# When the ACT queue issues the spill of each finished edge-code group, and the `spilled` semaphore

A Trainium2 kernel in raw Bass, reviewed for correctness before it was run.

## The reference

~~~python
import numpy as np
import jax
import jax.numpy as jnp
def _softmax(x, axis=-1):
    return jax.nn.softmax(x, axis=axis)
def _gelu(x):
    return jax.nn.gelu(x, approximate=True)
def _silu(x):
    return jax.nn.silu(x)
def _sigmoid(x):
    return jax.nn.sigmoid(x)
def _layernorm(x, axis=-1, eps=1e-05):
    m = jnp.mean(x, axis=axis, keepdims=True)
    v = jnp.var(x, axis=axis, keepdims=True)
    return (x - m) / jnp.sqrt(v + eps)
def _scatter_add(tgt, idx, src, axis=0):
    return tgt.at[idx].add(src)
def _segment_sum(src, seg, n):
    return jax.ops.segment_sum(src, seg, n)
kernel_name = 'mk_adj_ffn_d1_adj_r2_529861'
def setup_inputs(seed: int=0):
    np.random.seed(seed)
    _w = jnp.asarray
    def _rec_inputs():
        import jax
        import jax.numpy as jnp
        _gk = jax.random.key(seed)
        x = -0.0005207 + 1.001 * jax.random.normal(jax.random.fold_in(_gk, 1), (4096, 128), jnp.float32)
        _a = jax.random.bernoulli(jax.random.fold_in(_gk, 2), 0.00390625, (4096, 4096))
        _a = jnp.logical_or(_a, jnp.eye(4096, dtype=bool))
        _af = _a.astype(jnp.float32)
        adj = _af
        return (x, adj)
    x, adj = _rec_inputs()
    def _L0_gnn_setup():
        import jax, jax.numpy as jnp
        import numpy as np
        N = 4096
        F = 128
        NEG_INF = -9000000000000000.0
        ALPHA = 0.2
        THRESH = 1e-06
        key = jax.random.key(seed)
        k1, k2, k3, k4 = jax.random.split(key, 4)
        x = jax.random.normal(k1, (N, F), jnp.float32)
        h0 = jax.random.normal(k2, (N, F), jnp.float32)
        limit = float(np.sqrt(6.0 / (2 * F + 1)) * 1.414)
        a = jax.random.uniform(k3, (2 * F, 1), jnp.float32, -limit, limit)
        temp = jnp.zeros((5,), jnp.float32)
        adj = jax.random.bernoulli(k4, 0.005, (N, N)).astype(jnp.float32)
        adj = jnp.maximum(adj, jnp.eye(N, dtype=jnp.float32))
        return {'x': x, 'h0': h0, 'a': a, 'temp': temp, 'adj': adj, 'l': 1}
    _L0_gnn_all = _L0_gnn_setup()
    _L0_gnn_in = {k: v for k, v in _L0_gnn_all.items() if k in ('h0', 'a', 'temp')}
    del _L0_gnn_all
    def _L0_ffn_setup():
        import jax, jax.numpy as jnp
        import numpy as np
        D_MODEL = 128
        D_STATE = 64
        D_CONV = 4
        EXPAND = 2
        HEADDIM = 64
        D_INNER = EXPAND * D_MODEL
        NHEADS = D_INNER // HEADDIM
        CONV_DIM = D_INNER + 2 * D_STATE
        D_IN_PROJ = 2 * D_INNER + 2 * D_STATE + NHEADS
        CHUNK = 128
        EPS = 1e-05
        def segsum(a):
            T = a.shape[-1]
            cs = jnp.cumsum(a, axis=-1)
            ss = cs[..., :, None] - cs[..., None, :]
            mask = jnp.tril(jnp.ones((T, T), dtype=bool))
            return jnp.where(mask, ss, -jnp.inf)
        def mamba2_block(x, W_in, conv_w, conv_b, dt_bias, A_log, D, norm_w, W_out, W_lin, b_lin):
            Bsz, L, _ = x.shape
            zxbcdt = x @ W_in
            z, xBC, dt = jnp.split(zxbcdt, [D_INNER, D_INNER + CONV_DIM], axis=-1)
            xp = jnp.pad(xBC, ((0, 0), (D_CONV - 1, 0), (0, 0)))
            conv = conv_b + sum((xp[:, k:k + L, :] * conv_w[:, k] for k in range(D_CONV)))
            xBC = jax.nn.silu(conv)
            xh, Bmat, Cmat = jnp.split(xBC, [D_INNER, D_INNER + D_STATE], axis=-1)
            dt = jax.nn.softplus(dt + dt_bias)
            A = -jnp.exp(A_log)
            nc = L // CHUNK
            xh = xh.reshape(Bsz, nc, CHUNK, NHEADS, HEADDIM)
            Bc = Bmat.reshape(Bsz, nc, CHUNK, D_STATE)
            Cc = Cmat.reshape(Bsz, nc, CHUNK, D_STATE)
            dtc = dt.reshape(Bsz, nc, CHUNK, NHEADS)
            dA = jnp.einsum('bclh,h->bhcl', dtc, A)
            A_cum = jnp.cumsum(dA, axis=-1)
            Lmat = jnp.exp(segsum(dA))
            xdt = xh * dtc[..., None]
            Y_diag = jnp.einsum('bcln,bcsn,bhcls,bcshp->bclhp', Cc, Bc, Lmat, xdt)
            decay_states = jnp.exp(A_cum[..., -1:] - A_cum)
            states = jnp.einsum('bcln,bhcl,bclhp->bchpn', Bc, decay_states, xdt)
            chunk_decay = jnp.exp(A_cum[..., -1])
            def step(h, inp):
                s, d = inp
                return (h * d[..., None, None] + s, h)
            _, prevs = jax.lax.scan(step, jnp.zeros_like(states[:, 0]), (jnp.moveaxis(states, 1, 0), jnp.moveaxis(chunk_decay, 2, 0)))
            prevs = jnp.moveaxis(prevs, 0, 1)
            Y_off = jnp.einsum('bcln,bchpn,bhcl->bclhp', Cc, prevs, jnp.exp(A_cum))
            Y = (Y_diag + Y_off + xh * D[:, None]).reshape(Bsz, L, D_INNER)
            Y = Y * jax.nn.silu(z)
            Y = Y * jax.lax.rsqrt(jnp.mean(Y * Y, axis=-1, keepdims=True) + EPS) * norm_w
            out = Y @ W_out
            return out @ W_lin + b_lin
        key = jax.random.key(seed)
        ks = jax.random.split(key, 12)
        B, L = (8, 2048)
        def gauss(k, shape, scale):
            return jax.random.normal(k, shape, dtype=jnp.float32) * scale
        return {'x': gauss(ks[0], (B, L, D_MODEL), 1.0), 'W_in': gauss(ks[1], (D_MODEL, D_IN_PROJ), D_MODEL ** (-0.5)), 'conv_w': gauss(ks[2], (CONV_DIM, D_CONV), 0.3), 'conv_b': gauss(ks[3], (CONV_DIM,), 0.1), 'dt_bias': jax.random.uniform(ks[4], (NHEADS,), minval=-4.0, maxval=-1.0), 'A_log': jnp.log(jax.random.uniform(ks[5], (NHEADS,), minval=1.0, maxval=16.0)), 'D': jnp.ones((NHEADS,), jnp.float32), 'norm_w': jnp.ones((D_INNER,), jnp.float32), 'W_out': gauss(ks[6], (D_INNER, D_MODEL), D_INNER ** (-0.5)), 'W_lin': gauss(ks[7], (D_MODEL, D_MODEL), D_MODEL ** (-0.5)), 'b_lin': jnp.zeros((D_MODEL,), jnp.float32)}
    _L0_ffn_all = _L0_ffn_setup()
    _L0_ffn_in = {k: v for k, v in _L0_ffn_all.items() if k in ('W_in', 'conv_w', 'conv_b', 'dt_bias', 'A_log', 'D', 'norm_w', 'W_out', 'W_lin', 'b_lin')}
    del _L0_ffn_all
    return {'x': x, 'adj': adj, 'L0_gnn_h0': _L0_gnn_in['h0'], 'L0_gnn_a': _L0_gnn_in['a'], 'L0_gnn_temp': _L0_gnn_in['temp'], 'L0_ffn_W_in': _L0_ffn_in['W_in'], 'L0_ffn_conv_w': _L0_ffn_in['conv_w'], 'L0_ffn_conv_b': _L0_ffn_in['conv_b'], 'L0_ffn_dt_bias': _L0_ffn_in['dt_bias'], 'L0_ffn_A_log': _L0_ffn_in['A_log'], 'L0_ffn_D': _L0_ffn_in['D'], 'L0_ffn_norm_w': _L0_ffn_in['norm_w'], 'L0_ffn_W_out': _L0_ffn_in['W_out'], 'L0_ffn_W_lin': _L0_ffn_in['W_lin'], 'L0_ffn_b_lin': _L0_ffn_in['b_lin']}
def reference(x, adj, L0_gnn_h0, L0_gnn_a, L0_gnn_temp, L0_ffn_W_in, L0_ffn_conv_w, L0_ffn_conv_b, L0_ffn_dt_bias, L0_ffn_A_log, L0_ffn_D, L0_ffn_norm_w, L0_ffn_W_out, L0_ffn_W_lin, L0_ffn_b_lin):
    import jax
    import jax.numpy as jnp
    def _L0_gnn_ref(x, h0, a, temp, adj, l):
        import jax, jax.numpy as jnp
        import numpy as np
        N = 4096
        F = 128
        NEG_INF = -9000000000000000.0
        ALPHA = 0.2
        THRESH = 1e-06
        Fdim = x.shape[1]
        feat_1 = x @ a[:Fdim]
        feat_2 = x @ a[Fdim:]
        e = jax.nn.leaky_relu(feat_1 + feat_2.T, ALPHA)
        att = jnp.where(adj > 0, e, NEG_INF)
        U = jax.nn.softmax(att, axis=1)
        P = 0.5 * U
        prop_u = U @ x
        rowsum = jnp.sum(U * P, axis=1)
        coe = jax.nn.sigmoid(temp)
        xi = x * rowsum[:, None]
        feat_odd = prop_u - xi
        feat_even = x + prop_u - xi
        feat = coe[2] * feat_odd + (1.0 - coe[2]) * feat_even
        sgn = jnp.sign(feat)
        mod = jnp.abs(feat)
        mod = jnp.where(mod > THRESH, mod - THRESH, 0.0)
        feat = mod * sgn
        pu = U @ feat
        feat_odd2 = feat - coe[3] * pu
        feat_even2 = pu + feat_odd2 * rowsum[:, None]
        feat_odd2 = coe[0] * feat_odd2 + (1.0 - coe[0]) * h0
        out = coe[1] * feat_even2 + (1.0 - coe[1]) * feat_odd2
        return out
    def _L0_ffn_ref(x, W_in, conv_w, conv_b, dt_bias, A_log, D, norm_w, W_out, W_lin, b_lin):
        import jax, jax.numpy as jnp
        import numpy as np
        D_MODEL = 128
        D_STATE = 64
        D_CONV = 4
        EXPAND = 2
        HEADDIM = 64
        D_INNER = EXPAND * D_MODEL
        NHEADS = D_INNER // HEADDIM
        CONV_DIM = D_INNER + 2 * D_STATE
        D_IN_PROJ = 2 * D_INNER + 2 * D_STATE + NHEADS
        CHUNK = 128
        EPS = 1e-05
        def segsum(a):
            T = a.shape[-1]
            cs = jnp.cumsum(a, axis=-1)
            ss = cs[..., :, None] - cs[..., None, :]
            mask = jnp.tril(jnp.ones((T, T), dtype=bool))
            return jnp.where(mask, ss, -jnp.inf)
        def mamba2_block(x, W_in, conv_w, conv_b, dt_bias, A_log, D, norm_w, W_out, W_lin, b_lin):
            Bsz, L, _ = x.shape
            zxbcdt = x @ W_in
            z, xBC, dt = jnp.split(zxbcdt, [D_INNER, D_INNER + CONV_DIM], axis=-1)
            xp = jnp.pad(xBC, ((0, 0), (D_CONV - 1, 0), (0, 0)))
            conv = conv_b + sum((xp[:, k:k + L, :] * conv_w[:, k] for k in range(D_CONV)))
            xBC = jax.nn.silu(conv)
            xh, Bmat, Cmat = jnp.split(xBC, [D_INNER, D_INNER + D_STATE], axis=-1)
            dt = jax.nn.softplus(dt + dt_bias)
            A = -jnp.exp(A_log)
            nc = L // CHUNK
            xh = xh.reshape(Bsz, nc, CHUNK, NHEADS, HEADDIM)
            Bc = Bmat.reshape(Bsz, nc, CHUNK, D_STATE)
            Cc = Cmat.reshape(Bsz, nc, CHUNK, D_STATE)
            dtc = dt.reshape(Bsz, nc, CHUNK, NHEADS)
            dA = jnp.einsum('bclh,h->bhcl', dtc, A)
            A_cum = jnp.cumsum(dA, axis=-1)
            Lmat = jnp.exp(segsum(dA))
            xdt = xh * dtc[..., None]
            Y_diag = jnp.einsum('bcln,bcsn,bhcls,bcshp->bclhp', Cc, Bc, Lmat, xdt)
            decay_states = jnp.exp(A_cum[..., -1:] - A_cum)
            states = jnp.einsum('bcln,bhcl,bclhp->bchpn', Bc, decay_states, xdt)
            chunk_decay = jnp.exp(A_cum[..., -1])
            def step(h, inp):
                s, d = inp
                return (h * d[..., None, None] + s, h)
            _, prevs = jax.lax.scan(step, jnp.zeros_like(states[:, 0]), (jnp.moveaxis(states, 1, 0), jnp.moveaxis(chunk_decay, 2, 0)))
            prevs = jnp.moveaxis(prevs, 0, 1)
            Y_off = jnp.einsum('bcln,bchpn,bhcl->bclhp', Cc, prevs, jnp.exp(A_cum))
            Y = (Y_diag + Y_off + xh * D[:, None]).reshape(Bsz, L, D_INNER)
            Y = Y * jax.nn.silu(z)
            Y = Y * jax.lax.rsqrt(jnp.mean(Y * Y, axis=-1, keepdims=True) + EPS) * norm_w
            out = Y @ W_out
            return out @ W_lin + b_lin
        return mamba2_block(x, W_in, conv_w, conv_b, dt_bias, A_log, D, norm_w, W_out, W_lin, b_lin)
    x = x + _L0_gnn_ref(_layernorm(x, axis=-1), L0_gnn_h0, L0_gnn_a, L0_gnn_temp, adj, 1)
    x = x + _L0_ffn_ref(_layernorm(x, axis=-1)[None], L0_ffn_W_in, L0_ffn_conv_w, L0_ffn_conv_b, L0_ffn_dt_bias, L0_ffn_A_log, L0_ffn_D, L0_ffn_norm_w, L0_ffn_W_out, L0_ffn_W_lin, L0_ffn_b_lin)[0]
    return x
_drawn_inputs = setup_inputs
def setup_inputs(seed=0):
    import zlib
    import numpy as np
    out = dict(_drawn_inputs(seed))
    spreads = {'L0_gnn_temp': (0.0, 0.8),
     'L0_ffn_D': (1.0, 0.2),
     'L0_ffn_norm_w': (1.0, 0.2),
     'L0_ffn_b_lin': (0.0, 0.1)}
    factors = {'L0_ffn_A_log': 7.209}
    for name, (base, spread) in spreads.items():
        noise = np.random.default_rng([zlib.crc32(name.encode()), seed]).standard_normal(out[name].shape)
        drawn = base * np.exp(spread * noise) if base else spread * noise
        out[name] = jnp.asarray(drawn.astype(out[name].dtype))
    for name, factor in factors.items():
        out[name] = (out[name] * factor).astype(out[name].dtype)
    return out
~~~

## The kernel before

This version failed with a semaphore race:

~~~text
SemaphoreRace: Activation (I-5032) increments semaphore 152:spilled from 16 to 32 and is not ordered after DVE (I-10841)'s wait for it >= 16, which can be met by Activation (I-4857) (incremented it to 16) and also by this update: on hardware the wait may pass after either.
~~~

Parts that the change does not touch are left out, as marked.

~~~python
from contextlib import ExitStack
import numpy as np
import concourse.bass as bass
from concourse import mybir
F32 = mybir.dt.float32
F32R = mybir.dt.float32r
BF16 = mybir.dt.bfloat16
I8 = mybir.dt.int8
ALU = mybir.AluOpType
ACT = mybir.ActivationFunctionType
AX_X = mybir.AxisListType.X
P = 128
SHIFT = 30.0
THRESH = 1e-06
EPS = 1e-05
HUGE = 1e30
FREE = 2.0
LINK = 127.0
SLOPE = 0.2
def gnn_ffn_kernel(nc, x, adj, h0, a, temp, W_in, conv_w, conv_b, dt_bias, A_log, D, norm_w, W_out, W_lin, b_lin, out):
    N, F = x.shape
    NT = N // P
    IT = 4
    NG = NT // IT
    JB = 8
    NB = NT // JB
    BLOCKS = IT * NB
    JH = NT // BLOCKS
    XC = F + 2
    MASKS = 4
    TRB = 4
    EDGE_SLOTS = 8
# ... lines 33 to 38 left out
    f1_dram = nc.dram_tensor("f1_tiles", (NT, P), F32, kind="Internal").ap()
    code_dram = nc.dram_tensor("edge_codes", (NT, P, NT * P), I8, kind="Internal").ap()
    with ExitStack() as ctx:
        def sb(name, shape, dt=F32):
            return ctx.enter_context(nc.sbuf_tensor(name, shape, dt))
        def sem(name):
            return ctx.enter_context(nc.semaphore(name))
        def psum(name, shape, dt=F32):
            return ctx.enter_context(nc.psum_tensor(name, shape, dt))
        def shared(name, shape, dt, then):
            with nc.sbuf_tensor(name, shape, dt) as first:
# ... lines 50 to 58 left out
        ROOM_R = 2 * 4 * P + 2 * P
# ... lines 60 to 124 left out
        DI = W_out.shape[0]
        NH = dt_bias.shape[0]
        HD = DI // NH
        DS = (conv_w.shape[0] - DI) // 2
        TAPS = conv_w.shape[1]
        CB = conv_w.shape[0] // P
        KB = DI // P
# ... lines 132 to 183 left out
        names = """x_in0 x_in1 x_in2 x_in3 small_in temp_in const_ready stats_done rstd_done norm_done norm_late dots_done xT_done xT_copied
            f1col_done sums_done negf_ready fmax_done spread_done shift_done bias_ready ycol_hi ycol_done yA_prod yA_hi yA_done yC_prod yC_hi yC_done roww_done featsum_done colw_done f1_done f1_copied f1_out f1_laid ysum_done colmean_done coef_done
            a1_ready adj_in0 adj_in1 adj_in2 adj_in3 signed tr_done coded maskA_ready maskC_ready mm_done acc_read summed
            spilled scaled_done feat_done pch vch codes_in0 codes_in1 codes_in2 codes_in3 y2_prod y2_prod_pool y2_hi y2_done
            rowx_in0 rowx_in1 base_done x1_done x1b_done stored0 stored1 w_in w_ready w_turned w_copied w_mult w_done
# ... lines 189 to 192 left out
        S = {n: sem(n) for n in names}
        block = ctx.enter_context(nc.Block())
        R1 = NG * BLOCKS
        LEAD = 2
        SLOTS = 4
        STAGES = 5
# ... lines 199 to 213 left out
        LAST = NT - 1
# ... lines 215 to 238 left out
        XCH = 4
        TPC = NT // XCH
# ... lines 241 to 248 left out
        SPILL_AT = 2
        F1_AT = 13
        FIRST = [(0, 0), (0, 1), (0, 2), (1, 0), (1, 1), (0, 3), (1, 2), (1, 3)]
        Y2_AT = [[0, 1], [2, 3], [], [4, 5], [6, 7], [8, 9], [], [10, 11], [12, 13], [14, 15], [], [16, 17], [18, 19], [20, 21], [22], [23], [24, 25, 26, 27]]
        @block.sync
        def _(sp):
# ... lines 255 to 281 left out
            with nc.sync.Fori(1, NG // 2) as u:
                for par in range(2):
                    for h in range(BLOCKS):
                        load_adj(u * 2 + par, h)
            def load_codes(T, k):
                row = sp.snap(T) if not isinstance(T, int) else T
# ... lines 288 to 543 left out
        def _(dve):
            v = nc.vector
            def statistics(k):
# ... lines 547 to 549 left out
                for t in range(k * TPC, (k + 1) * TPC):
                    dve.wait_ge(S["vch"], t + 1)
                    last = v.bn_aggr(mv[:, t, :], stats[:, t, :])
                last.then_inc(S["stats_done"], 1)
            def normalise(k):
                dve.wait_ge(S["rstd_done"], k + 1)
# ... lines 556 to 596 left out
            def turned(jt):
                words = ps[jt // JH % TRB][:, :].bitcast(I8)
                return words.rearrange("p (i r y) -> p i r y", i=IT, y=4)[:, :, :, 2 + jt % JH]
            def codes(G, par, jt):
                n = G * NT + jt
                dve.wait_ge(S["tr_done"], n + 1)
                rows = bass.ds(v.snap(G * 512) if not isinstance(G, int) else G * 512, 512)
                v.scalar_tensor_tensor(
                    out=code[par][:, :, jt * P:(jt + 1) * P], in0=f1_rows[:, rows].rearrange("p (i r) -> p i r", i=IT),
                    scalar=neg_f2[:, jt:jt + 1], in1=turned(jt),
                    op0=ALU.is_le, op1=ALU.subtract).then_inc(S["coded"], 1)
            def mask_c(n, src, b):
                wait(dve, "mm_done", n - (MASKS - 1))
                v.tensor_scalar(maskC[:, b % MASKS], src, 1.0 - LINK, None, ALU.is_equal).then_inc(S["maskC_ready"], 1)
            def mask1(G, par, b):
                if b >= BLOCKS:
                    G, par, b = G + 1, 1 - par, b - BLOCKS
                it, ch = b // NB, b % NB
                dve.wait_ge(S["coded"], G * NT + (NT if it else (ch + 1) * JB))
                mask_c(G * BLOCKS + b, code[par][:, it, ch * JB * P:(ch + 1) * JB * P], b)
            def sum1(T, k):
                row = v.snap(T) if not isinstance(T, int) else T
# ... lines 619 to 623 left out
            def feat1(T, k):
# ... lines 625 to 634 left out
                else:
                    end_chain()
            def supertile(G, par, first=False, last=False):
                for b in range(BLOCKS):
                    it, ch = b // NB, b % NB
                    if not (last and b + LEAD >= BLOCKS):
                        mask1(G, par, b + LEAD)
                    if not last:
                        if b == 0:
                            wait(dve, "maskA_ready", G * BLOCKS)
# ... lines 645 to 649 left out
                        for j in range(JH):
                            codes(G + 1, 1 - par, b * JH + j)
                    if ch == 2 and not (first and it < 1):
                        sum1(G * IT + (it - 1), (it - 1) % 2)
# ... lines 654 to 703 left out
            G = NG - 1
# ... lines 705 to 829 left out
            def convolve(c, kc, between, y_of=None):
# ... lines 831 to 855 left out
                dve.wait_ge(S["ew_ready"], c + 1)
                last = step(v.tensor_scalar(two, e, 2.0, None, ALU.add))
                conv_step(4)
                dve.wait_ge(S["vch"], last)
                last = step(v.reciprocal(two, two))
                conv_step(5)
                dve.wait_ge(S["vch"], last)
                last = step(v.tensor_tensor(si, e, two, ALU.mult))
                conv_step(6)
                dve.wait_ge(S["vch"], last)
                last = step(v.tensor_tensor(horner[:, 0, :, 1:6], si.unsqueeze(2).broadcast_to([P, NH, 5]),
                                            si.unsqueeze(2).broadcast_to([P, NH, 5]), ALU.mult))
                conv_step(7)
                dve.wait_ge(S["vch"], last)
                last = step(v.tensor_tensor_scan(horner[:, 2].rearrange("p h c -> p (h c)"), horner[:, 0].rearrange("p h c -> p (h c)"),
                                                 horner[:, 1].rearrange("p h c -> p (h c)"), 0.0, ALU.mult, ALU.add))
                conv_step(8)
                dve.wait_ge(S["vch"], last)
                last = step(v.tensor_tensor(p, horner[:, 2, :, 5], si, ALU.mult))
                off = y_state(*y_of) if y_of is not None else None
                wait(dve, "xdt_ready", c - 1)
                wait(dve, "p_cum", c - 1)
                dve.wait_ge(S["vch"], last)
                last = step(v.scalar_tensor_tensor(out=tiny[:, 2 + kc, 0:NH], in0=tiny[:, 8, 0:NH], scalar=0.0, in1=p, op0=ALU.max, op1=ALU.add))
                if off is not None:
                    y_within(off)
                dve.wait_ge(S["vch"], last)
                v.tensor_tensor(tiny[:, 2 + kc, NH:2 * NH], tiny[:, 2 + kc, 0:NH], a_row, ALU.mult).then_inc(S["dt_ready"], 1)
            def make_gate(c, kc):
                zdt, ztan, _, _ = in_buffers(c)
                dve.wait_ge(S["zt_ready"], c + 1)
                wait(dve, "yg_ready", c - 1)
                v.scalar_tensor_tensor(out=gate[:, kc], in0=ztan, scalar=1.0, in1=zdt[:, 0:DI], op0=ALU.add, op1=ALU.mult).then_inc(S["gate_done"], 1)
            def make_xbc(c, kc):
                _, _, conv, gate_t = in_buffers(c)
                dve.wait_ge(S["ctan_ready"], c + 1)
                wait(dve, "p_y", c - 1)
                wait(dve, "cT_ready", c - 1)
                v.scalar_tensor_tensor(out=xbc[:, kc], in0=gate_t, scalar=1.0, in1=conv, op0=ALU.add, op1=ALU.mult).then_inc(S["conv_ready"], 1)
            def slot(s_, k, now, then, ok):
                def mask(j):
                    if isinstance(s_, int) and (s_ == 0 and j + LEAD < NB or s_ == 1 and j < LEAD):
                        return
                    if (now if j + LEAD < NB else then):
                        mask2(s_ * NB + (j + LEAD), (k + (j + LEAD) // NB) % SLOTS, j + LEAD)
                    if isinstance(s_, int) and s_ == 0 and j == NB - 1:
                        mask2(6, 1, 2)
                        mask2(7, 1, 3)
                k2 = k % 2
                kt = (k - 1) % 2
                if isinstance(s_, int) and s_ == 1:
                    second_mean()
                if ok[4]:
                    dve.wait_ge(S["p_o"], s_ - 4)
                if ok[3]:
                    masked = masked_g(s_ - 4)
                if ok[0]:
                    summed = sum_parts(s_ - 1, kt)
                if ok[3]:
                    mix(s_ - 4, masked)
                mask(0)
                if ok[0]:
                    update_x1(s_ - 1, kt, join_parts(summed))
                mask(1)
                if ok[4]:
                    output(s_ - 5, 1 - k2, (k - 1) % SLOTS)
                seen = moments(s_ - 1, kt) if ok[0] else None
                def between():
                    if seen is not None:
                        join_moments(seen)
                if ok[1]:
                    convolve(s_ - 2, k2, between, (s_ - 4, k2) if ok[3] else None)
                else:
                    between()
                if ok[3]:
                    y_gated(s_ - 4, k2)
                mask(2)
                if ok[1]:
                    make_gate(s_ - 2, k2)
                    make_xbc(s_ - 2, k2)
                mask(3)
                if isinstance(s_, int) and s_ == 0:
                    weights()
                if isinstance(s_, int) and s_ == 1:
                    weights_joined()
                end_chain()
            def drain():
                def nothing():
                    pass
                def y_of(c):
                    y_within(y_state(c, c % 2))
                    y_gated(c, c % 2)
                dve.wait_ge(S["p_o"], NT - 4)
                masked = masked_g(LAST - 3)
                summed = sum_parts(LAST, LAST % 2)
                joined = join_parts(summed)
                update_x1(LAST, LAST % 2, joined)
                seen = moments(LAST, LAST % 2)
                mix(LAST - 3, masked)
                join_moments(seen)
                output(LAST - 4, (LAST - 4) % 2, (LAST - 4) % SLOTS)
                convolve(LAST - 1, (LAST - 1) % 2, nothing, (LAST - 3, (LAST - 3) % 2))
                y_gated(LAST - 3, (LAST - 3) % 2)
                masked = masked_g(LAST - 2)
                mix(LAST - 2, masked)
                make_gate(LAST - 1, (LAST - 1) % 2)
                make_xbc(LAST - 1, (LAST - 1) % 2)
                convolve(LAST, LAST % 2, nothing, (LAST - 2, (LAST - 2) % 2))
                y_gated(LAST - 2, (LAST - 2) % 2)
                output(LAST - 3, (LAST - 3) % 2, (LAST - 3) % SLOTS)
                make_gate(LAST, LAST % 2)
                make_xbc(LAST, LAST % 2)
                mix(LAST - 1, masked_g(LAST - 1))
                output(LAST - 2, (LAST - 2) % 2, (LAST - 2) % SLOTS)
                mix(LAST, masked_g(LAST))
                y_of(LAST - 1)
                y_of(LAST)
                output(LAST - 1, (LAST - 1) % 2, (LAST - 1) % SLOTS)
                output(LAST, LAST % 2, LAST % SLOTS)
                end_chain()
            schedule(v, slot)
            drain()
        @block.scalar
        def _(act):
            s = nc.scalar
            s.preload_act_table_set("exp_and_others")
            def sign(G, h, first=False):
                n = G * BLOCKS + h
                act.wait_ge(S[f"adj_in{h % 4}"], (G * 4 + (h // 4 + 1)) * 16)
                if not first:
                    wait(act, "tr_done", (n - EDGE_SLOTS + 1) * JH)
                pair = edges[:, h % EDGE_SLOTS].bitcast(I8).rearrange("p i (w e) -> p i e w", e=JH)
                s.activation(pair, adj_in[:, h % 4].rearrange("p i (e w) -> p i e w", e=JH), ACT.Relu, bias=FREE, scale=HUGE).then_inc(S["signed"], 1)
            def f1_copy(c):
                act.wait_ge(S["f1_done"], c + 1)
                s.copy(f1_rows[:, c * 512:(c + 1) * 512], f1_bank(c)[:, :]).then_inc(S["f1_copied"], 1)
            def normalise(k):
                act.wait_ge(S["rstd_done"], k + 1)
                for t in range(k * TPC, (k + 1) * TPC):
                    s.activation(xn[:, t, :], xn[:, t, :], ACT.Identity, bias=shift_mean[:, t:t + 1], scale=rstd[:, t:t + 1]).then_inc(S["norm_done"], 1)
            def turned_copy(q):
                act.wait_ge(S["xT_done"], q + 1)
                s.copy(xnT[:, q * 512:(q + 1) * 512], accA[q % 2][:, :]).then_inc(S["xT_copied"], 1)
            normalise(0)
            turned_copy(0)
            normalise(1)
            turned_copy(1)
            normalise(2)
            f1_copy(0)
            sign(0, 0, first=True)
            sign(0, 1, first=True)
            for q in range(2, 5):
                turned_copy(q)
            sign(0, 2, first=True)
            turned_copy(5)
            turned_copy(6)
            sign(0, 3, first=True)
            act.wait_ge(S["bias_ready"], 1)
            s.activation(colw[:, 0, :, 0], f2col[:], ACT.Exp, bias=grow[:, 7:8])
            s.activation(colw[:, 1, :, 0], f2col[:], ACT.Exp, bias=grow[:, 5:6], scale=SLOPE).then_inc(S["colw_done"], 1)
            turned_copy(7)
            sign(0, 4)
            act.wait_ge(S["colw_done"], 2)
            s.copy(Y[:, :, :, 0, F:XC], colw[:].rearrange("p s t c -> p t s c")).then_inc(S["ycol_hi"], 1)
            def y_high_one(q, side):
                act.wait_ge(S["yC_prod" if side else "yA_prod"], q + 1)
                s.copy(Y[:, q * JB:(q + 1) * JB, side, 0, 0:F], y_first(q, side)).then_inc(S["yC_hi" if side else "yA_hi"], 1)
            def y2_high(t):
                act.wait_ge(S["feat_done" if t < NT - 2 else "last_feat"], t + 1 if t < NT - 2 else 1)
                if t == 0:
                    act.wait_ge(S["signed"], NG * BLOCKS)
                if t == JB:
                    act.wait_ge(S["coded"], NG * NT)
                if t == 2 * JB:
                    act.wait_ge(S["tr_done"], NG * NT)
                if t == 3 * JB:
                    act.wait_ge(S["spilled"], NG * 16)
                if t >= 3 * JB:
                    used = R1 - BLOCKS + ((t - 3 * JB) // 2 + 1) * NB
                    act.wait_ge(S["maskA_ready"], used)
                    act.wait_ge(S["maskC_ready"], used)
                for side in range(2):
                    s.activation(y2_of(t, side)[:, 0], xn[:, t, :], ACT.Copy, scale=colw[:, side, t, 0:1]).then_inc(S["y2_hi"], 1)
            def mask_a(n, src, b):
                wait(act, "mm_done", n - (MASKS - 1))
                s.activation(maskA[:, b % MASKS], src, ACT.Relu, bias=1.0 - LINK, scale=-1.0).then_inc(S["maskA_ready"], 1)
            def mask1(G, par, b):
                if b >= BLOCKS:
                    G, par, b = G + 1, 1 - par, b - BLOCKS
                it, ch = b // NB, b % NB
                act.wait_ge(S["coded"], G * NT + (NT if it else (ch + 1) * JB))
                mask_a(G * BLOCKS + b, code[par][:, it, ch * JB * P:(ch + 1) * JB * P], b)
            def read_acc(T, k, cols, round_two=0):
                row = s.snap(T) if not isinstance(T, int) else T
                early = 2 if round_two and isinstance(T, int) and T == 0 else 0
                act.wait_ge(S["mm_done"], T * NB + (NB + early + round_two * R1))
                if round_two:
                    wait(act, "x1_done", T - 1)
                else:
                    wait(act, "scaled_done", T - 1)
                w = roww[:, bass.ds(row, 1), 0:1].rearrange("p a b -> p (a b)")
                src = accA[k][:, 0:2 * cols].rearrange("p (a b) -> p a b", a=2)
                if round_two:
                    s.mul(acc_s[:, k, :, 0:cols], src, w).then_inc(S["acc_read"], 1)
                else:
                    s.mul(acc_q[:, k], src[:, :, F + 1], w)
                    s.mul(acc_s[:, k, :, 0:F + 1], src[:, :, 0:F + 1], w).then_inc(S["acc_read"], 1)
            def spill(G, par):
                row = s.snap(G * IT) if not isinstance(G, int) else G * IT
                act.wait_ge(S["coded"], (G + 1) * NT)
                s.dma_start(code_dram[bass.ds(row, IT)].rearrange("i p j -> p i j"), code[par][:]).then_inc(S["spilled"], 16)
            def supertile(G, par, first=False, last=False):
                for b in range(BLOCKS):
                    it, ch = b // NB, b % NB
                    if not last:
                        sign(G + 1, b)
                    if not (last and b + LEAD >= BLOCKS):
                        mask1(G, par, b + LEAD)
                    if b == SPILL_AT:
                        spill(G, par)
                    if ch == 1 and not (first and it == 0):
                        read_acc(G * IT + (it - 1), (it - 1) % 2, XC)
            f1_copy(1)
            f1_copy(2)
            y_high_one(0, 0)
            sign(0, 5)
            f1_copy(3)
            y_high_one(0, 1)
            f1_copy(4)
            sign(0, 6)
            f1_copy(5)
            f1_copy(6)
            sign(0, 7)
            f1_copy(7)
            y_high_one(1, 0)
            sign(0, 8)
            y_high_one(1, 1)
            mask1(0, 0, 0)
            sign(0, 9)
            act.wait_ge(S["temp_in"], 16)
            s.activation(grow[:, 0:5], grow[:, 0:5], ACT.Exp, scale=-1.0).then_inc(S["coef_done"], 1)
            sign(0, 10)
            sign(0, 11)
            y_high_one(2, 0)
            sign(0, 12)
            y_high_one(2, 1)
            mask1(0, 0, 1)
            sign(0, 13)
            sign(0, 14)
            y_high_one(3, 0)
            sign(0, 15)
            act.wait_ge(S["f1col_done"], 1)
            s.activation(hcol[:, 0], accA[1][:, 0:NT], ACT.Relu, bias=grow[:, 8:9], scale=SLOPE - 1.0)
            s.activation(hcol[:, 1], accA[1][:, 0:NT], ACT.Relu, bias=grow[:, 9:10], scale=1.0 - SLOPE).then_inc(S["roww_done"], 1)
            y_high_one(3, 1)
            act.wait_ge(S["roww_done"], 1)
            s.activation(roww[:, :, 0], hcol[:, 0], ACT.Exp, bias=-SHIFT, scale=-1.0)
            s.activation(roww[:, :, 1], hcol[:, 1], ACT.Exp, scale=-1.0).then_inc(S["roww_done"], 1)
            supertile(0, 0, first=True)
            with s.Fori(0, NG // 2 - 1) as u:
                supertile(u * 2 + 1, 1)
                supertile(u * 2 + 2, 0)
            def mask2(n, k, j):
                b = j % NB
                if isinstance(n, int) and n < 2 * NB:
                    T, ch = FIRST[n]
                    act.wait_ge(S[f"codes_in{T}"], 16)
                    mask_a(n + R1, code0[:, T, ch * JB * P:(ch + 1) * JB * P], b)
                    return
                act.wait_ge(S[f"codes_in{k}"], code_count(n, k, b))
                mask_a(n + R1, code0[:, k, b * JB * P:(b + 1) * JB * P], b)
            G = NG - 1
            for b in range(BLOCKS):
                it, ch = b // NB, b % NB
                if b + LEAD < BLOCKS:
                    mask1(G, 1, b + LEAD)
                else:
                    mask2(b + LEAD - BLOCKS, 0, b + LEAD - BLOCKS)
                if ch == (0 if it == IT - 1 else 1):
                    read_acc(G * IT + (it - 1), (it - 1) % 2, XC)
                for t in Y2_AT[b]:
                    y2_high(t)
            mask2(2, 0, 2)
            for t in Y2_AT[BLOCKS][:-2]:
                y2_high(t)
            read_acc(NT - 1, 1, XC)
            for t in Y2_AT[BLOCKS][-2:]:
                y2_high(t)
            mask2(3, 0, 3)
            for t in range(NT - 4, NT):
                y2_high(t)
            def turn_c(c, kc):
                act.wait_ge(S["conv_ready"], c + 1)
                wait(act, "p_y", c - 1)
                s.copy(cT[0:DS, kc], xbc[DS:P, kc, CB - 1]).then_inc(S["cT_ready"], 1)
            def copy_xT(c):
                act.wait_ge(S["p_xT"], c + 1)
                wait(act, "p_in", c)
                s.copy(xn2T, x_turned(c)).then_inc(S["xT_ready"], 1)
            def read_inputs(c, kc):
                zdt, _, conv, _ = in_buffers(c)
                first, second = in_banks(c)
                own = isinstance(c, int) and c == LAST
                act.wait_ge(S["p_in"], c + 1)
                if not own:
                    wait(act, "dt_ready", c)
                    wait(act, "gate_done", c)
                s.copy(zdt, first[:, 0:DI + NH]).then_inc(S["zcopy"], 1)
                wait(act, "conv_pre", c - 1)
                s.copy(hist[:, kc, :, TAPS - 1:], second[:, 0:CB * P].rearrange("p (c w) -> p c w", c=CB))
                if not own:
                    wait(act, "conv_ready", c)
                for cb in range(CB):
                    m = s.activation(conv[:, cb], second[:, cb * P:(cb + 1) * P], ACT.Identity, bias=conv_bt[:, cb:cb + 1],
                                     scale=conv_wt[:, cb, TAPS - 1:TAPS])
                m.then_inc(S["in_read"], 1)
                if not own:
                    act.wait_ge(S["in_read"], c + 1)
                    wait(act, "conv_pre", c)
                    s.copy(hist[:, 1 - kc, :, 0:TAPS - 1], hist[:, kc, :, P:P + TAPS - 1]).then_inc(S["halo_done"], 1)
            def exp_logit(c):
                act.wait_ge(S["nv_ready"], c + 1)
                wait(act, "dt_ready", c)
                s.activation(tiny[:, 10, 0:NH], tiny[:, 9, 0:NH], ACT.Exp).then_inc(S["ew_ready"], 1)
            def tanh_z(c):
                zdt, ztan, _, _ = in_buffers(c)
                act.wait_ge(S["zcopy"], c + 1)
                s.activation(ztan, zdt[:, 0:DI], ACT.Tanh).then_inc(S["zt_ready"], 1)
            def second_norm(c, kc):
                act.wait_ge(S["rstd2"], c + 1)
                wait(act, "p_xT", c - 1)
                s.activation(xn2[:, kc], x1[:, kc], ACT.Identity, bias=tiny[:, 1, 2:3], scale=tiny[:, 1, 1:2]).then_inc(S["xn2_ready"], 1)
            def tanh_conv(c):
                _, _, conv, gate_t = in_buffers(c)
                act.wait_ge(S["conv_pre"], c + 1)
                if not (isinstance(c, int) and c == LAST):
                    wait(act, "conv_ready", c)
                s.activation(gate_t, conv, ACT.Tanh).then_inc(S["ctan_ready"], 1)
            def decays(c, kc):
                act.wait_ge(S["p_cum"], c + 1)
                wait(act, "p_s", c)
                wait(act, "y_read", c - 1)
                wait(act, "ps_ready", c - 1)
                s.activation(tiny[:, 4 + kc, :], ps[2][:, 0:2 * NH], ACT.Exp)
                wait(act, "mix_ready", c)
                s.activation(expD, ps[3][:, 0:NH * P].rearrange("p (h w) -> p h w", h=NH), ACT.Exp).then_inc(S["exp_done"], 1)
                for h in range(NH):
                    m = s.activation(xdt[:, h * HD:(h + 1) * HD], ps[2][:, P + h * HD:P + (h + 1) * HD], ACT.Copy,
                                     scale=tiny[:, 2 + kc, h:h + 1])
                    m.then_inc(S["xl_ready"], 1)
            def decayed_x(c):
                s.copy(bl, ps[2][:, P + DI:P + DI + P]).then_inc(S["bl_ready"], 1)
                act.wait_ge(S["exp_done"], c + 1)
                act.wait_ge(S["xl_ready"], (c + 1) * NH)
                for h in range(NH):
                    last = s.activation(xdtd[:, h * HD:(h + 1) * HD], xdt[:, h * HD:(h + 1) * HD], ACT.Copy, scale=expD[:, h, P - 1:P])
                last.then_inc(S["xdt_ready"], 1)
            def copy_yT(c):
                act.wait_ge(S["p_yT"], c + 1)
                wait(act, "p_o", c)
                s.copy(yT, y_turned(c).rearrange("p (c w) -> p c w", c=KB)).then_inc(S["yT_ready"], 1)
            def sum_squares(c):
                wait(act, "rs_ready", c)
                act.wait_ge(S["yg_ready"], c + 1)
                wait(act, "ssq_ready", c)
                s.activation(junk, yg, ACT.Square, accum_out=tiny[:, 6, 1:2]).then_inc(S["ssq_ready"], 1)
            def slot(s_, k, now, then, ok):
                def mask(j):
                    if isinstance(s_, int) and (s_ == 0 and j + LEAD < NB or s_ == 1 and j < LEAD):
                        return
                    if (now if j + LEAD < NB else then):
                        mask2(s_ * NB + (j + LEAD), (k + (j + LEAD) // NB) % SLOTS, j + LEAD)
                    if isinstance(s_, int) and s_ == 0 and j == NB - 1:
                        mask2(6, 1, 2)
                        mask2(7, 1, 3)
                if ok[0]:
                    read_acc(s_ - 1, (k - 1) % 2, F, 1)
                if ok[2]:
                    turn_c(s_ - 3, (k - 3) % 2)
                if ok[1]:
                    copy_xT(s_ - 2)
                mask(0)
                if ok[1]:
                    read_inputs(s_ - 2, k % 2)
                    exp_logit(s_ - 2)
                mask(1)
                if ok[1]:
                    tanh_z(s_ - 2)
                mask(2)
                if ok[0]:
                    second_norm(s_ - 1, (k - 1) % 2)
                if ok[1]:
                    tanh_conv(s_ - 2)
                if ok[2]:
                    decays(s_ - 3, (k - 3) % 2)
                    decayed_x(s_ - 3)
                if ok[3]:
                    copy_yT(s_ - 4)
                    sum_squares(s_ - 4)
                mask(3)
                if isinstance(s_, int) and s_ == 0:
                    act.wait_ge(S["w_in"], 16 * 13)
                    s.activation(a_row, a_row, ACT.Exp).then_inc(S["w_ready"], 1)
            def drain():
                read_acc(LAST, LAST % 2, F, 1)
                turn_c(LAST - 2, (LAST - 2) % 2)
                copy_xT(LAST - 1)
                read_inputs(LAST - 1, (LAST - 1) % 2)
                second_norm(LAST, LAST % 2)
                exp_logit(LAST - 1)
                tanh_z(LAST - 1)
                copy_xT(LAST)
                decays(LAST - 2, (LAST - 2) % 2)
                tanh_conv(LAST - 1)
                read_inputs(LAST, LAST % 2)
                decayed_x(LAST - 2)
                exp_logit(LAST)
                tanh_z(LAST)
                copy_yT(LAST - 3)
                sum_squares(LAST - 3)
# ... lines 1276 to 1290 left out
        def _(pe):
            t_ = nc.tensor
            def turn(G, b, first=False):
                pe.wait_ge(S["signed"], G * BLOCKS + b + 1)
                if not (first and b < TRB):
                    pe.wait_ge(S["coded"], G * NT + (b - TRB + 1) * JH)
                for it in range(IT):
                    m = t_.matmul(ps[b % TRB][:, it * P:(it + 1) * P], edges[:, b % EDGE_SLOTS, it], ident2[:], start=True, stop=True)
# ... lines 1299 to 1342 left out
            def products(n, k, b, ch, cols, y=None, between=None):
# ... lines 1344 to 1362 left out
                m.then_inc(S["mm_done"], 1)
            def supertile(G, par, first=False, last=False):
                for b in range(BLOCKS):
                    it, ch = b // NB, b % NB
# ... lines 1367 to 1374 left out
                    products(G * BLOCKS + b, it % 2, b, ch, XC, 1 if first and it == 0 else None)
                    if not last:
                        turn(G + 1, b)
            def free_acc(T):
# ... lines 1379 to 1399 left out
            with t_.Fori(0, NG // 2 - 1) as u:
                supertile(u * 2 + 1, 1)
                supertile(u * 2 + 2, 0)
            supertile(NG - 1, 1, last=True)
            def turn_weights():
                pe.wait_ge(S["w_in"], 16 * 13)
# ... lines 1406 to 1574 left out
_INS = ['x', 'adj', 'L0_gnn_h0', 'L0_gnn_a', 'L0_gnn_temp', 'L0_ffn_W_in', 'L0_ffn_conv_w', 'L0_ffn_conv_b',
        'L0_ffn_dt_bias', 'L0_ffn_A_log', 'L0_ffn_D', 'L0_ffn_norm_w', 'L0_ffn_W_out', 'L0_ffn_W_lin', 'L0_ffn_b_lin']
_OUTS = [((4096, 128), 'float32')]
def kernel(**inputs):
# ... lines 1579 to 1584 left out
    for name in _INS:
        arr = _np.ascontiguousarray(inputs[name])
        arrays[f"in_{name}_dram"] = arr
        args.append(nc.dram_tensor(f"in_{name}_dram", arr.shape, _mybir.dt.from_np(arr.dtype), kind="ExternalInput").ap())
    for i, (shape, dtype) in enumerate(_OUTS):
        dt = _mybir.dt.from_np(_np.dtype(dtype))
        args.append(nc.dram_tensor(f"out_{i}_dram", shape, dt, kind="ExternalOutput").ap())
# ... lines 1592 to 1595 left out
~~~

## The change

Round one builds int8 edge codes in two alternating SBUF buffers and spills each finished group to `code_dram` from the ACT queue. Round two reloads the codes from there. The change makes a spill wait until the vector engine has produced the first code of the following group, which it does only after its own wait on the previous spill. Two different spills can therefore no longer meet the same DVE wait on `spilled`, and a group with no successor keeps the old threshold.

~~~diff
--- before.py
+++ after.py
@@ -1059,11 +1059,11 @@
                     s.mul(acc_s[:, k, :, 0:cols], src, w).then_inc(S["acc_read"], 1)
                 else:
                     s.mul(acc_q[:, k], src[:, :, F + 1], w)
                     s.mul(acc_s[:, k, :, 0:F + 1], src[:, :, 0:F + 1], w).then_inc(S["acc_read"], 1)
-            def spill(G, par):
+            def spill(G, par, last):
                 row = s.snap(G * IT) if not isinstance(G, int) else G * IT
-                act.wait_ge(S["coded"], (G + 1) * NT)
+                act.wait_ge(S["coded"], (G + 1) * NT + (0 if last else 1))
                 s.dma_start(code_dram[bass.ds(row, IT)].rearrange("i p j -> p i j"), code[par][:]).then_inc(S["spilled"], 16)
             def supertile(G, par, first=False, last=False):
                 for b in range(BLOCKS):
                     it, ch = b // NB, b % NB
@@ -1071,9 +1071,9 @@
                         sign(G + 1, b)
                     if not (last and b + LEAD >= BLOCKS):
                         mask1(G, par, b + LEAD)
                     if b == SPILL_AT:
-                        spill(G, par)
+                        spill(G, par, last)
                     if ch == 1 and not (first and it == 0):
                         read_acc(G * IT + (it - 1), (it - 1) % 2, XC)
             f1_copy(1)
             f1_copy(2)
~~~

## The check

The check is the build for the chip, then a run in the instruction-level simulator with its race detector on. The run must end, and the outputs must be finite and agree with the reference within bounds. The ways it can end:

A. it passes
B. a data race: two accesses to the same memory (SBUF, PSUM or DRAM) that nothing orders, a PSUM bank conflict among them
C. a semaphore race: a wait that different increments can meet, or an increment or clear that is not ordered with a wait and can change what the wait sees
D. deadlock or hang: instructions wait on each other for ever, whether the build finds the cycle, the simulator stops, or the run times out
E. NaN or inf turns up in an output or on the way
F. wrong values: finite, but they differ from the reference by more than the check allows
G. a read of memory that was never written or still holds another tile's data, or an access out of bounds
H. the build refuses the kernel: no space, an operand or instruction that the hardware rules do not allow, or a check of the builder such as low-precision accumulation
I. the chip stops the program with an error

## The review, before the run

Sizes: N=4096, so NT=32, IT=4, NG=8, NB=4, BLOCKS=16 and JH=2.

**The reported race.** In supertile G, DVE writes group G+1 into `code[1 - par]`. That buffer held group G-1, so DVE must first wait for `spilled >= G*16`. The wait lies in the omitted lines, but the message names it: DVE, `>= 16`, which fits G=1.

The old spill(G) needed only `coded >= (G+1)*NT`, and that is reached at the end of DVE supertile G-1. At b=2, ACT's `mask1(G, par, 4)` waits for `mm_done >= 16G+1`. That product uses masks made in the previous supertile, so it proves nothing about DVE's wait. The 16→32 update was therefore unordered. The Trainium skill, "DMA: Bandwidth & Descriptors", explains the danger: two DMAs in flight on one semaphore can fill each other's count.

**The new order.** The threshold is now 33, 65, …, 225 for G=0..6. Count (G+1)*NT+1 is the increment of `codes(G + 1, 1 - par, 0)`. DVE issues it in supertile G, b=0, after the `spilled` wait. Only DVE increments `coded`, in program order. The chain is DVE wait, code, `coded`, ACT wait, DMA, so spill(G) follows both the wait and the completion of spill(G-1). The threshold still covers every code of group G.

**Deadlock from the later wait.**
- Code 0 of G+1 needs `tr_done` from PE `turn(G + 1, 0)`, which follows products(16G).
- The turn needs `signed >= 16(G+1)+1`; ACT ran `sign(G + 1, 0)` at b=0, before the spill at b=2.
- The turn's `coded` threshold is (G+1)*32-6, already met.
- Products(16G) uses masks 16G, made one supertile earlier through LEAD=2. ACT already waits for this product in mask1 at b=2.
- The accumulator for T=4G needs the read of 4G-2, which is in ACT supertile G-1, b=13.
- DVE at b=0 needs `mm_done >= 16G-1`, `maskA_ready >= 16G` and spill(G-1). None waits on ACT past b=2 of supertile G.
- For G=0 there is no earlier spill to wait for, and `supertile(0, 0, first=True)` on DVE still writes codes(1).

No cycle found.

**End of the loop.** ACT calls supertile for G=0 and then three trips of two, so G=0..6, always with `last=False`. In supertile 6 the threshold 225 is met by codes(7, 1, 0). It is not a wait for a code that never comes.

**Buffer reuse.** `code[par]` is rewritten in supertile G+1 only after `spilled >= (G+1)*16`. The DMA leaves at b=2 of supertile G, so the later issue adds no write under the read. The masks only read that buffer.

**Call and operands.** The only visible call passes the new argument. The wait is still an affine register expression, now with +1. DMA shapes, dtypes and numerics are unchanged.

**Least trust: the eighth spill.** `y2_high` waits for `S["spilled"], NG * 16`, which is 128. The ACT supertiles give 7×16=112. ACT's unrolled last group contains no `spill`, so the `last` branch is dead code. Group 7 must be spilled from another queue, presumably SP after its adjacency loads, in omitted lines. If nobody issues it, ACT hangs at y2_high(24).

If that spill can overlap a wait for 112, for instance before the first code reload, the same kind of semaphore race returns. It must wait for `coded >= 256` for its own data, which already places it after DVE's last `spilled >= 96` wait. The explicit 128, and a tail schedule tuned around it, suggest the eighth spill exists. The earlier run stopped at the second spill, so it proves nothing about this stretch.

Chances: A 0.68, B 0.05, C 0.10, D 0.10, E 0.01, F 0.03, G 0.01, H 0.01, I 0.01.

Forecast: A.

## The result

The version deadlocked.

~~~text
DeadlockException: Deadlock detected!
simulate(): machine quiescent with 14 timeline(s) still parked — deadlock:
  core 0 I-3005: parked on SemWait { wait: SyncWait { sync_type: semaphore, id: 163, ant_name: Some("y2_hi"), wait_mode: sem_ge_imm, wait_value: Some(49), wait_reg: None }, receive_overhead_ns: 7 }
  core 0 I-3007: parked on DeviceAcquire { device: Engine { engine: DVE, component: WAIT_STAGE }, role: OTHER, parts: DeviceParts { mask: 65535, mode: 0 } }
  core 0 I-3009: parked on DeviceAcquire { device: Engine { engine: DVE, component: WAIT_STAGE }, role: OTHER, parts: DeviceParts { mask: 65535, mode: 0 } }
  core 0 I-3011: parked on DeviceAcquire { device: Engine { engine: DVE, component: WAIT_STAGE }, role: OTHER, parts: DeviceParts { mask: 65535, mode: 0 } }
  core 0 I-3013: parked on DeviceAcquire { device: Engine { engine: DVE, component: WAIT_STAGE }, role: OTHER, parts: DeviceParts { mask: 65535, mode: 0 } }
  core 0 I-3015: parked on DeviceAcquire { device: Engine { engine: DVE, component: WAIT_STAGE }, role: OTHER, parts: DeviceParts { mask: 65535, mode: 0 } }
  core 0 I-3017: parked on DeviceAcquire { device: Engine { engine: DVE, component: WAIT_STAGE }, role: OTHER, parts: DeviceParts { mask: 65535, mode: 0 } }
  core 0 I-3019: parked on DeviceAcquire { device: Engine { engine: DVE, component: WAIT_STAGE }, role: OTHER, parts: DeviceParts { mask: 65535, mode: 0 } }
  core 0 I-3021: parked on DeviceAcquire { device: Engine { engine: DVE, component: WAIT_STAGE }, role: OTHER, parts: DeviceParts { mask: 65535, mode: 0 } }
  core 0 I-411: parked on SemWait { wait: SyncWait { sync_type: semaphore, id: 152, ant_name: Some("spilled"), wait_mode: sem_ge_imm, wait_value: Some(128), wait_reg: None }, receive_overhead_ns: 0 }
  core 0 I-5658: parked on SemWait { wait: SyncWait { sync_type: semaphore, id: 152, ant_name: Some("spilled"), wait_mode: sem_ge_imm, wait_value: Some(128), wait_reg: None }, receive_overhead_ns: 4 }
  core 0 I-8845: parked on SemWait { wait: SyncWait { sync_type: semaphore, id: 150, ant_name: Some("acc_read"), wait_mode: sem_ge_imm, wait_value: Some(32), wait_reg: None }, receive_overhead_ns: 12 }
  core 0 I-884: parked on SemWait { wait: SyncWait { sync_type: semaphore, id: 154, ant_name: Some("feat_done"), wait_mode: sem_ge_imm, wait_value: Some(30), wait_reg: None }, receive_overhead_ns: 35 }
  core 0 I-886: parked on DeviceAcquire { device: Engine { engine: Pool, component: WAIT_STAGE }, role: OTHER, parts: DeviceParts { mask: 65535, mode: 0 } }
  The program has branches, so an instruction said to be still to come may never run.
[cut]
~~~

## The repair

A later version passed the same check. Against the failing version:

~~~diff
--- before.py
+++ after.py
@@ -1127,18 +1127,20 @@
             G = NG - 1
             for b in range(BLOCKS):
                 it, ch = b // NB, b % NB
                 if b + LEAD < BLOCKS:
                     mask1(G, 1, b + LEAD)
                 else:
                     mask2(b + LEAD - BLOCKS, 0, b + LEAD - BLOCKS)
                 if ch == (0 if it == IT - 1 else 1):
                     read_acc(G * IT + (it - 1), (it - 1) % 2, XC)
+                if b == BLOCKS - LEAD:
+                    spill(G, 1, True)
                 for t in Y2_AT[b]:
                     y2_high(t)
             mask2(2, 0, 2)
             for t in Y2_AT[BLOCKS][:-2]:
                 y2_high(t)
             read_acc(NT - 1, 1, XC)
             for t in Y2_AT[BLOCKS][-2:]:
                 y2_high(t)
             mask2(3, 0, 3)
~~~

## Why

**The fault.** The eighth group of codes is never spilled, but the code waits for eight spills. `spill` is a local function of the ACT block, and its only printed call is `spill(G, par, last)` inside ACT's `supertile`. ACT runs that function for G=0 and then in `Fori(0, NG // 2 - 1)`, three trips of two, so G=0..6. Each spill adds 16, which makes 7×16=112.

ACT's last group, G=7, is a separate loop, `for b in range(BLOCKS)`. It calls `mask1`, `mask2`, `read_acc` and `y2_high`, but not `spill`. Yet `y2_high` says `act.wait_ge(S["spilled"], NG * 16)`, which is 128.

This is not a cycle between two engines. The increment from 112 to 128 does not exist, so the waiters have no holder.

**How the message comes about.**
- The `spilled` wait sits at `t == 3 * JB`, that is t=24. `Y2_AT[0]` to `Y2_AT[15]` hold tiles 0..23, and tile 24 comes first in `Y2_AT[BLOCKS][:-2]`.
- Each tile increments `y2_hi` twice, so ACT leaves it at 48. DVE's I-3005 is parked on `y2_hi` for 49, the first increment of tile 24. The other parked DVE instructions queue behind it.
- `read_acc` runs for T=0..30 up to b=12 of the last group, so `acc_read` stands at 31. `read_acc(NT - 1, 1, XC)` comes after y2_high(24) in ACT's code. I-8845 is parked on 32.
- Two instructions, I-411 and I-5658, are parked on `spilled` for 128. The two counts above place ACT at this wait, so one of them is ACT's. The message does not name their engines.
- I-884 waits for `feat_done` 30. With DVE stopped this is plausibly a further consequence, but the lines that would show it are left out.

**What the change did.** The diff neither adds nor removes a call of `spill` for G=7. The gap was already in the earlier version, whose run stopped first at the race on the update from 16 to 32. The `+ 1` threshold did not block this run: ACT is in order, and reaching y2_high(24) puts it past all seven spills. The earlier race was not reported again.

**The repair.** `if b == BLOCKS - LEAD: spill(G, 1, True)` runs at b=14 of the last group. It issues group 7 from `code[1]`, the buffer that DVE's supertile 6 filled with par=0, through `1 - par`.

With `last` true the threshold is `(G+1) * NT` = 256, exactly the number of codes made. The ordinary 257 would never come. The new line stands ahead of y2_high(24) in ACT's code; behind it, ACT would wait for its own later DMA.

The count now reaches 8×16=128, and 128 cannot be met before all eight spills have landed. This is a cure: without it group 7's codes were never written to `code_dram`. The printed repair has no other line.

**Not settled.** Why b=14 was chosen is not shown. It follows `mask2(0, 0, 0)`, which waits on `codes_in0`. Whether that order is needed against another wait on `spilled`, or whether an earlier b would pass, was not run.

## On a chip

A chip would hang as well: in the code only 112 of the 128 counts are ever issued, so ACT's in-order queue stops at that wait and the program cannot end. The Trainium skill, "Debugging Trainium Hangs", lists an unsatisfiable semaphore wait among the usual causes of a kernel hang; this version itself was not run on a chip.

## The review in hindsight

The review named the cause and chose another letter. Under "Least trust" it counted "7×16=112" against 128, said the `last` branch was dead code, and said where it would end: "If nobody issues it, ACT hangs at y2_high(24)." The run stopped exactly there.

The step that went wrong is "Group 7 must be spilled from another queue, presumably SP", backed by "The explicit 128, and a tail schedule tuned around it, suggest the eighth spill exists." A wait for a value was taken as evidence that something produces it. The SP lines are left out, so another queue could not be excluded, but the printed lines leaned the other way. `spill` is local to ACT and had just been given a `last` parameter whose true branch no printed call reached. Its threshold, `(0 if last else 1)`, fits only a group with no successor, G=7. An unreachable branch made for exactly that group points to a missing call in ACT's unrolled tail.

Its check of the `+ 1` threshold held: the run passed all seven spills.

## What to carry to other kernels

When a steady loop is followed by a hand-unrolled last trip, list every call of the loop body and, for each one, find it in the tail or the reason why the tail does not need it. Then multiply the increments over all trips and compare the total with the largest wait. A new parameter whose special branch no call reaches can mark a call that is missing. A run that stopped at an earlier error says nothing about the code after it, so a fault that was already there can show up once that error is fixed.
